# A change to a kernel

A Trainium2 kernel in raw Bass. Each change is traced through the code before it is run; then its result is given, and at the end why.

## The inputs

From the reference program:

~~~python
kernel_name = 'mk_vit_tower_cls_d1_tok_img512_r4_51b2c3'
~~~

The reference program's inputs, by name, type and shape:

~~~text
x: float32 [64, 3, 96, 96]
cls_tok: float32 [1, 1, 128]
L0_tok_w: float32 [128, 768]
L0_tok_b: float32 [128]
L0_attn_Wq: float32 [128, 128]
L0_attn_Wk: float32 [128, 128]
L0_attn_Wv: float32 [128, 128]
L0_attn_Wb: float32 [8, 128]
L0_attn_mixing: float32 [8, 128]
L0_attn_Wd: float32 [128, 128]
L0_attn_bd: float32 [128]
L0_ffn_g1: float32 [128, 8]
L0_ffn_g2: float32 [8, 128, 8]
L0_ffn_W1: float32 [8, 8, 128, 256]
L0_ffn_b1: float32 [8, 8, 256]
L0_ffn_W2: float32 [8, 8, 256, 128]
L0_ffn_b2: float32 [8, 8, 128]
~~~

## The kernel

This version passes the check below. Parts that the changes do not touch are left out, as marked.

~~~python
from contextlib import ExitStack
import concourse.bass as bass
from concourse import mybir
P = 128
IMAGES = 64
PATCHES = 36
TOK = PATCHES + 1
D = 128
K_CHUNKS = 3 * 16 * 16 // P
HEADS = 8
DH = D // HEADS
T = IMAGES * TOK
TILES = -(-T // P)
TP = TILES * P
LAST = T - (TILES - 1) * P
GROUP = 8
GROUPS_OF_IMAGES = IMAGES // GROUP
GP = GROUP * PATCHES
GT = GROUP * TOK
PAIRS = IMAGES // 2
PT = 2 * TOK
HS = HEADS * TOK
NG = 8
NE = 8
EXPERTS = NG * NE
HID = 2 * D
PICKS = 4
EXPERT_TILES = T * PICKS // P + EXPERTS
SLOTS = EXPERT_TILES * P
RING = 6
SPLITS = 3
EPS = 1e-5
SCALE = (D / HEADS) ** -0.5
MID = T // 2
LOW = -3.0e38
C_TOKW = 0
C_Q = C_TOKW + K_CHUNKS * P
C_K = C_Q + D
C_V = C_K + D
C_D = C_V + D
C_R = C_D + D
C_B = C_R + NG + EXPERTS
# ... lines 43 to 47 left out
C_ALL = C_BD + 1
# ... lines 49 to 53 left out
FP16 = mybir.dt.float16
I32 = mybir.dt.int32
ds = bass.ds
def build(nc, patches, small, w1_dram, w2_dram, b2_dram, out):
    assert T * PICKS % P == 0 and EXPERT_TILES % RING == 0 and PAIRS % 2 == 0 and GROUPS_OF_IMAGES % 2 == 0
    with ExitStack() as ctx:
# ... lines 60 to 63 left out
        bank = [ctx.enter_context(nc.psum_tensor(f"bank{i}", [P, 512], F32)) for i in range(8)]
# ... lines 65 to 67 left out
        w1 = sb("w1", [P, EXPERTS * HID])
        w2 = sb("w2", [P, EXPERTS * HID])
        b2 = sb("b2", [EXPERTS, D])
        wp = sb("wp", [P, C_ALL])
# ... lines 72 to 74 left out
        earlier = sb("earlier", [P, P], BF16)
        ones_b = sb("ones_b", [P, P], BF16)
        ones_f = sb("ones_f", [P, EXPERTS])
        eps = sb("eps", [P, 1])
        iota8 = sb("iota8", [P, NE])
        iota_slot = sb("iota_slot", [P, P], FP16)
        iota_tile = sb("iota_tile", [P, EXPERT_TILES], FP16)
        tile_no = sb("tile_no", [P, 2])
        tok_val = sb("tok_val", [P, TILES])
# ... lines 84 to 87 left out
        def at(shape, dt=F32):
            n = 1
            for s in shape[1:]:
                n *= s
            words = n if dt in (F32, I32) else -(-n // 2)
            a = arena[0:shape[0], used[0]:used[0] + words]
            used[0] += words
            assert used[0] <= arena_words, used[0]
            if dt != F32:
                a = a.bitcast(dt)
            if len(shape) > 2:
                names = "abcd"[:len(shape) - 1]
                a = a.rearrange("p (" + " ".join(names) + ") -> p " + " ".join(names),
                                **{k: s for k, s in zip(names, shape[1:])})
            return a
        xnT = at([P, T])
        qT = at([P, TP])
        kT = at([P, T])
        used_ab = used[0]
        x_sb = w2[:, 0:K_CHUNKS * GP * GROUPS_OF_IMAGES].rearrange("p (g c n) -> p g c n", c=K_CHUNKS, n=GP)
        bias_parts = w1[0:HEADS, 0:SPLITS * T // 2].bitcast(BF16).rearrange("p (s t) -> p s t", s=SPLITS)
        squares = at([P, GT])
        spread = at([P, GT])
        inv = at([P, GT])
        cb_f = at([HEADS, GT])
        cb_r = at([HEADS, GT])
        cb_m = at([HEADS, GT])
# ... lines 115 to 117 left out
        km = at([P, 2, 2, HS])
        bias_row = at([SPLITS, 2, HEADS * PT], BF16)
        v_sb = at([P, 2, 2, D])
        e_sb = at([P, 2, HEADS, 64])
        top = at([P, 2, HEADS])
        total = at([P, 2, HEADS])
        inv_total = at([P, 2, HEADS])
# ... lines 125 to 127 left out
        ctxT = sb("ctxT", [P, PT])
# ... lines 129 to 136 left out
        tile_expert = at([1, 2 * P], I32)
# ... lines 138 to 165 left out
        cmp = at([P, EXPERTS])
        e_col = at([P, 2])
        pos_f = at([P, TILES, PICKS])
# ... lines 169 to 176 stand in the diff
        xgT = at([P, 2, P])
        hid = at([P, 2, HID])
        hidT = at([P, 2, 2, P])
        y_sb = at([P, RING, D])
        used[0] = used_c
        pos_now = at([P, 2, PICKS], I32)
        y_got = at([P, 2, PICKS, D])
        c_now = at([P, 2, 2, EXPERTS])
        cT = at([EXPERTS, 2, P])
        acc = at([P, 2, D])
        S = {n: sem(n) for n in """
# ... lines 188 to 194 stand in the diff
            route gap_ready exp_ready mask_ready rank_mm c_ready share_ready step_c ecol_ready erow_mm tiles_known
            onehot_done table_mm table_done rank_read
            idx_copied x_turned xT_done hidden_mm hidden_done hidden_turned relu_done y_mm y_done
            pos_copied c_copied c_turned cT_done b2_mm base_done acc_step acc_done""".split()}
        gathered = [sem(f"gathered{r}") for r in range(RING)]
        y_stored = [sem(f"y_stored{r}") for r in range(RING)]
# ... lines 201 to 205 left out
        def steps(eng, n, lag, step, ahead=0):
            first = (lag + 3) // 2 * 2
            last = n - ahead - (n - ahead - first) % 2
            for i in range(first):
                step(i, i % 2, i, n)
            if last > first:
                with_loop(eng, first, last, 2, lambda i: (step(i, 0, None, n), step(i + 1, 1, None, n)))
            for i in range(last, n + lag):
                step(i, i % 2, i, n)
        def with_loop(eng, a, b, stride, body):
            with eng.Fori(a // stride, b // stride, 1) as n:
                body(n * stride)
        def live(known, lag, n):
# ... lines 219 to 224 stand in the diff
            sp.dma_start(wp[:, :], small).then_inc(S["small_loaded"], 16)
            for g in range(2):
                sp.dma_start(x_sb[:, g], patches[g]).then_inc(x_loaded[g], 16)
            with sp.Fori(1, GROUPS_OF_IMAGES // 2, 1) as turn:
                g = turn * 2
                for r in range(2):
                    sp.wait_ge(x_loaded[r], g * 8)
# ... lines 232 to 252 stand in the diff
            with sp.Fori(0, (TILES - 1) // 2, 1) as turn:
                i = turn * 2
                store_xn(i, 0)
                store_xn(i + 1, 1)
            store_xn(TILES - 1, 0)
# ... lines 258 to 264 stand in the diff
                i = turn * 2
                for r in range(2):
                    sp.wait_ge(S["acc_done"], i + r + 1)
                    sp.dma_start(rows[ds((i + r) * P, P)], acc[:, r]).then_inc(out_stored[r], 16)
            sp.wait_ge(S["acc_done"], TILES)
            sp.dma_start(rows[(TILES - 1) * P:T], acc[0:LAST, 0]).then_inc(out_stored[0], 16)
            sp.wait_ge(out_stored[0], 16 * (TILES // 2 + 1))
            sp.wait_ge(out_stored[1], 16 * (TILES // 2))
        @block.gpsimd
        def _(pool):
# ... lines 275 to 295 left out
            g.iota(tok_val[:, 0:TILES - 1], pattern=[[P, TILES - 1]], base=-MID, channel_multiplier=1,
                   allow_small_or_imprecise_dtypes=True)
# ... lines 298 to 321 stand in the diff
                n_c[0] += 1
                ins.then_inc(S["step_c"], 1)
# ... lines 324 to 342 left out
            def gather(j, r, again):
# ... lines 344 to 346 left out
                g.indirect_dma_start(xg[:, r], None, xn_dram, bass.IndirectOffsetOnAxis(idx_now[:, r:r + 1], 0)
                                     ).then_inc(gathered[r], 16)
# ... lines 349 to 354 left out
            for r in range(RING):
                pool.wait_ge(y_stored[r], 16 * (EXPERT_TILES // RING))
# ... lines 357 to 370 left out
        @block.scalar
        def _(act):
# ... lines 373 to 420 stand in the diff
                             ).then_inc(S["h_rowed"], 1)
            steps(act, TILES, 0, rows_of_h)
            act.wait_ge(S["var_ready"], 1)
            s.activation(sd2, var2, ACT.Sqrt, bias=eps[:, :]).then_inc(S["spread2_done"], 1)
            def rows_of_xn(i, r, known, n):
                act.wait_ge(S["xn_turned"], i + 1)
                if past(known, 2):
                    act.wait_ge(S["logit_mm"], i - 1)
                s.activation(xnT2[:, r], bank[2 + r][:, 0:P], ACT.Copy).then_inc(S["xnT_done"], 1)
            steps(act, TILES, 0, rows_of_xn)
# ... lines 431 to 452 stand in the diff
            def biases(i, r, known, n):
                if live(known, 0, n):
                    if past(known, 2):
# ... lines 456 to 461 left out
                    s.activation(cT[:, r], bank[r][0:EXPERTS, 0:P], ACT.Copy).then_inc(S["cT_done"], 1)
            steps(act, TILES, 0, biases)
        @block.tensor
        def _(pe):
# ... lines 466 to 515 stand in the diff
                        last = t.matmul(scores, ones_b[0:SPLITS, 0:64],
                                        bias_row[:, r].rearrange("s (h a t) -> s h a t", h=HEADS, a=2)[:, :, a],
# ... lines 518 to 548 stand in the diff
                            last = t.matmul(bank[4 + h % 2][64 * a:64 * a + TOK, (h // 2) * DH:(h // 2 + 1) * DH],
# ... lines 550 to 561 stand in the diff
                if past(known, 2):
                    pe.wait_ge(S["h_rowed"], i - 1)
# ... lines 564 to 583 left out
            for k in range(len(rank)):
                n = min(per, regions - k * per)
                t.matmul(rank[k][:, 0:n * EXPERTS], earlier[:, :], seen[:, k * per:k * per + n], start=True, stop=False,
                         skip_group_check=True)
            for j in range(TILES):
                for k in range(len(rank)):
                    a, b = max(j + 1, k * per), min(regions, (k + 1) * per)
                    if a < b:
                        last = t.matmul(rank[k][:, (a - k * per) * EXPERTS:(b - k * per) * EXPERTS], ones_b[:, :],
                                        seen[:, j].unsqueeze(1).to_broadcast([P, b - a, EXPERTS]),
                                        start=False, stop=(j == TILES - 1), skip_group_check=True)
            last.then_inc(S["rank_mm"], 1)
            pe.wait_ge(S["ecol_ready"], 1)
# ... lines 597 to 657 stand in the diff
                if past(known, 2):
                    pe.wait_ge(S["cT_done"], i - 1)
# ... lines 660 to 666 left out
        def _(dve):
            v = nc.vector
            dve.wait_ge(S["small_loaded"], 16)
            dve.wait_ge(S["consts_made"], 1)
            v.tensor_copy(hT[:, 0:T].rearrange("p (b t) -> p b t", t=TOK)[:, :, 0],
# ... lines 672 to 737 stand in the diff
                    last.then_inc(S["xs_copied"], 1)
                    dve.wait_ge(S["exped"], p + 1)
                    v.tensor_reduce(total[:, r], e_sb[:, r, :, 0:TOK], AX.X, ALU.add
                                    ).then_inc(S["summed"], 1)
# ... lines 742 to 762 stand in the diff
                        dve.wait_ge(S["h_turned"], i - 1)
                    v.tensor_copy(hs[:, r], hT[:, ds(i * P, P)]).then_inc(S["hs_copied"], 1)
                if live(known, 1, n):
# ... lines 766 to 775 left out
            v.tensor_scalar(mean2, mean2, 0.5, None, ALU.mult).then_inc(S["var_step"], 1)
# ... lines 777 to 779 left out
            v.tensor_scalar(var2, var2, 1.0 / D, None, ALU.mult).then_inc(S["var_ready"], 1)
# ... lines 781 to 831 left out
            v.tensor_tensor(gap[:, 1], best[:, 1, 1], best[:, 1, 0], ALU.subtract).then_inc(S["gap_ready"], 1)
# ... lines 833 to 847 left out
            for a in range(2):
                for b in range(2):
                    sh2 = share[:, 1, b, :].rearrange("p (i a) -> p i a", a=2)[:, :, a]
                    last = v.tensor_tensor(wk[:, :, a, b], share[:, 0, a, 0:TILES], sh2, ALU.mult)
# ... lines 852 to 869 left out
            for k in range(-(-TILES // per)):
                n = min(per, TILES - k * per)
                last = v.tensor_tensor(prod[:, k * per:k * per + n].rearrange("p i g e -> p i (g e)"),
# ... lines 873 to 892 left out
            link(v.tensor_copy(hi_f, hi_i))
            link(v.scalar_tensor_tensor(out=lo_f, in0=hi_f, scalar=-float(P), in1=pos_f, op0=ALU.mult, op1=ALU.add))
# ... lines 895 to 912 stand in the diff
            dve.wait_ge(S["c_ready"], 1)
            def idx_copy(j, slot):
# ... lines 915 to 934 stand in the diff
            with dve.Fori(2, EXPERT_TILES // RING - 1, 1) as it:
                for slot in range(RING):
                    expert(it * RING + slot, slot % 2, None, EXPERT_TILES, slot, it)
            for j in range(EXPERT_TILES - RING, EXPERT_TILES + 3):
                expert(j, j % 2, j, EXPERT_TILES, j % RING, j // RING)
            for r in range(RING):
                dve.wait_ge(y_stored[r], 16 * (EXPERT_TILES // RING))
            def pos_copy(i, r):
                v.tensor_copy(pos_now[:, r], pos_i[:, ds(i, 1)].rearrange("p i k -> p (i k)")).then_inc(S["pos_copied"], 1)
            pos_copy(0, 0)
            pos_copy(1, 1)
            def combine(i, r, known, n):
# ... lines 947 to 952 left out
                dve.wait_ge(y_fetched[r], (i - r) * 8 * PICKS + 16 * PICKS)
                for k in range(PICKS):
                    ins = v.scalar_tensor_tensor(out=acc[:, r], in0=y_got[:, r, k],
                                                 scalar=weight[:, ds(i, 1), k], in1=acc[:, r], op0=ALU.mult, op1=ALU.add)
                    if k < PICKS - 1:
                        ins.then_inc(S["acc_step"], 1)
                        dve.wait_ge(S["acc_step"], i * (PICKS - 1) + k + 1)
# ... lines 960 to 971 left out
def kernel(x, cls_tok, L0_tok_w, L0_tok_b, L0_attn_Wq, L0_attn_Wk, L0_attn_Wv, L0_attn_Wb, L0_attn_mixing, L0_attn_Wd,
# ... lines 973 to 985 left out
        a(L0_tok_b).reshape(D, 1), a(cls_tok).reshape(D, 1), a(L0_attn_bd).reshape(D, 1)], axis=1)
    w1 = a(L0_ffn_W1).reshape(EXPERTS, D, HID).transpose(1, 0, 2).reshape(D, EXPERTS * HID)
    w2 = a(L0_ffn_W2).reshape(EXPERTS, 2, P, D).transpose(2, 0, 1, 3).reshape(P, EXPERTS * HID)
# ... lines 989 to 997 left out
~~~

## The check

Each version is built for the chip and then run in the instruction-level simulator with its race detector on. The run must end, and the outputs must be finite and agree with the reference within bounds. A version can fail by a data race, a semaphore race, a deadlock, NaN or inf, wrong values, a read of memory that it has not written, or a refusal by the build. The simulator fills memory that was never written with NaN and refuses most reads of bytes that still belong to an earlier tile.

## Change 1, to the kernel above

~~~diff
--- before.py
+++ after.py
@@ -169,8 +169,8 @@
         hi_i = at([P, TILES, PICKS], I32)
         hi_f = at([P, TILES, PICKS])
         lo_f = at([P, TILES, PICKS])
-        onehot_slot = at([P, PICKS, P], FP16)
-        onehot_tile = at([P, PICKS, EXPERT_TILES], FP16)
+        onehot_slot = at([P, 2, PICKS, P], FP16)
+        onehot_tile = at([P, 2, PICKS, EXPERT_TILES], FP16)
         used[0] = used_c
         idx_now = at([P, RING], I32)
         xg = at([P, RING, D])
@@ -188,7 +188,8 @@
             small_loaded b2_loaded w1_loaded w2_loaded bias_stored xn_stored_a xn_stored_b out_stored_a out_stored_b
             x_loaded_a x_loaded_b bias_loaded_a bias_loaded_b
             identity_made consts_made pool_step cls_placed
-            embed_mm h_placed center_mm squared var_mm spread_done inv_done xn_done qk_mm q_done k_done bias_split split_step
+            embed_mm h_placed center_mm squared var_mm spread_done inv_done xn_done qk_mm q_done k_done
+            bias_scaled high_done high_left middle_done middle_left bias_split
             xs_copied qs_copied km_done score_mm v_mm v_done maxed lessened exped summed inverted probs_done
             probs_turned pT_done context_mm ctx_copied context_turned ctxT_done project_mm h_added pads_done
             hs_copied h_turned h_rowed stat_done var_step var_ready spread2_done inv2_done xn_rowed xn_turned xnT_done logit_mm logit_done
@@ -219,6 +220,33 @@
             return known is None or 0 <= known - lag < n
         def past(known, m):
             return known is None or known >= m
+        def ahead_by_lag(eng, lags):
+            for name, lag in lags.items():
+                eng.sem_inc(S[name], lag)
+        def expert_steps(eng, step, lags):
+            deep = max(lags)
+            low = min(lags)
+            def turn_of(j0, known):
+                if known is None or known >= RING:
+                    count = RING + deep - low
+                    _, e = nc.values_load_multi_w_load_instructions(
+                        tile_expert[0:1, ds(j0 - deep, count)], engines=(eng.engine,), min_val=0, max_val=EXPERTS - 1)
+                    first = -deep
+                elif known == 0:
+                    count = RING - low
+                    _, e = nc.values_load_multi_w_load_instructions(
+                        tile_expert[0:1, 0:count], engines=(eng.engine,), min_val=0, max_val=EXPERTS - 1)
+                    first = 0
+                for slot in range(RING):
+                    k = None if known is None else known + slot
+                    if k is not None and k >= EXPERT_TILES + deep:
+                        break
+                    mine = [e[slot - lag - first] if 0 <= slot - lag - first < len(e) else None for lag in lags]
+                    step(j0 + slot, slot % 2, k, EXPERT_TILES, *mine)
+            turn_of(0, 0)
+            with eng.Fori(1, EXPERT_TILES // RING, 1) as it:
+                turn_of(it * RING, None)
+            turn_of(EXPERT_TILES, EXPERT_TILES)
         block = ctx.enter_context(nc.Block())
         @block.sync
         def _(sp):
@@ -232,21 +260,26 @@
                     sp.dma_start(x_sb[:, ds(g + r, 1)], patches[ds(g + r, 1)].rearrange("g p c n -> p g c n")
                                  ).then_inc(x_loaded[r], 16)
             sp.dma_start(b2[:, :], b2_dram).then_inc(S["b2_loaded"], 16)
-            sp.wait_ge(S["bias_split"], GROUPS_OF_IMAGES)
+            sp.wait_ge(S["bias_split"], GROUPS_OF_IMAGES + 2)
             for s in range(SPLITS):
                 sp.dma_start(bias_dram[s], bias_parts[:, s]).then_inc(S["bias_stored"], 16)
             sp.wait_ge(S["bias_stored"], 16 * SPLITS)
+            pieces = PAIRS // 2
+            piece = EXPERTS * HID // pieces
+            def load_weights(k):
+                sp.dma_start(w1[:, ds(k * piece, piece)], w1_dram[:, ds(k * piece, piece)]).then_inc(S["w1_loaded"], 16)
+                sp.dma_start(w2[:, ds(k * piece, piece)], w2_dram[:, ds(k * piece, piece)]).then_inc(S["w2_loaded"], 16)
             for r in range(2):
                 sp.dma_start(bias_row[:, r].rearrange("s (h t) -> s h t", h=HEADS),
                              bias_dram[:, :, r * PT:(r + 1) * PT]).then_inc(bias_loaded[r], 16)
-            sp.dma_start(w1[:, :], w1_dram).then_inc(S["w1_loaded"], 16)
-            sp.dma_start(w2[:, :], w2_dram).then_inc(S["w2_loaded"], 16)
+            load_weights(0)
             with sp.Fori(1, PAIRS // 2, 1) as turn:
                 p = turn * 2
                 for r in range(2):
                     sp.wait_ge(S["score_mm"], p + r - 1)
                     sp.dma_start(bias_row[:, r].rearrange("s (h t) -> s h t", h=HEADS),
                                  bias_dram[:, :, ds((p + r) * PT, PT)]).then_inc(bias_loaded[r], 16)
+                load_weights(turn)
             def store_xn(i, r):
                 sp.wait_ge(S["xn_rowed"], i + 1)
                 sp.dma_start(xn_dram[ds(i * P, P)], xn_row[:, r]).then_inc(xn_stored[r], 16)
@@ -258,7 +291,7 @@
             with sp.Fori(0, EXPERT_TILES // RING, 1) as turn:
                 j = turn * RING
                 for r in range(RING):
-                    sp.wait_ge(S["y_done"], j + r + 1)
+                    sp.wait_ge(S["y_done"], j + r + 1 + 3)
                     sp.dma_start(y_dram[ds((j + r) * P, P)], y_sb[:, r]).then_inc(y_stored[r], 16)
             rows = out.rearrange("b s d -> (b s) d")
             with sp.Fori(0, (TILES - 1) // 2, 1) as turn:
@@ -298,24 +331,25 @@
             g.iota(tok_val[0:LAST, TILES - 1:TILES], pattern=[[P, 1]], base=(TILES - 1) * P - MID, channel_multiplier=1,
                    allow_small_or_imprecise_dtypes=True).then_inc(S["consts_made"], 1)
             mix = wp[:, C_MIX:C_MIX + HEADS].unsqueeze(2).to_broadcast([P, HEADS, TOK])
+            def mix_keys(p, r):
+                for a in range(2):
+                    last = g.tensor_tensor(
+                        km[:, r, a].rearrange("p (h s) -> p h s", h=HEADS),
+                        kT[:, ds(p * PT + a * TOK, TOK)].unsqueeze(1).to_broadcast([P, HEADS, TOK]), mix, ALU.mult)
+                last.then_inc(S["km_done"], 1)
+            pool.wait_ge(S["bias_split"], GROUPS_OF_IMAGES + 2)
+            pool.wait_ge(S["k_done"], GROUPS_OF_IMAGES + 2)
+            mix_keys(0, 0)
             def attend(p, r, known, n):
-                if live(known, 0, n):
-                    if known == 0:
-                        pool.wait_ge(S["k_done"], GROUPS_OF_IMAGES)
-                        pool.wait_ge(S["bias_split"], GROUPS_OF_IMAGES)
-                    if past(known, 2):
-                        pool.wait_ge(S["score_mm"], p - 1)
-                    for a in range(2):
-                        last = g.tensor_tensor(
-                            km[:, r, a].rearrange("p (h s) -> p h s", h=HEADS),
-                            kT[:, ds(p * PT + a * TOK, TOK)].unsqueeze(1).to_broadcast([P, HEADS, TOK]), mix, ALU.mult)
-                    last.then_inc(S["km_done"], 1)
-                if live(known, 1, n):
-                    pool.wait_ge(S["inverted"], p)
-                    e = e_sb[:, 1 - r, :, 0:TOK]
-                    g.tensor_tensor(e, e, inv_total[:, 1 - r].unsqueeze(2).to_broadcast([P, HEADS, TOK]), ALU.mult
-                                    ).then_inc(S["probs_done"], 1)
-            steps(pool, PAIRS, 1, attend)
+                if known is None or known + 1 < n:
+                    if past(known, 1):
+                        pool.wait_ge(S["score_mm"], p)
+                    mix_keys(p + 1, 1 - r)
+                pool.wait_ge(S["inverted"], p + 1)
+                e = e_sb[:, r, :, 0:TOK]
+                g.tensor_tensor(e, e, inv_total[:, r].unsqueeze(2).to_broadcast([P, HEADS, TOK]), ALU.mult
+                                ).then_inc(S["probs_done"], 1)
+            steps(pool, PAIRS, 0, attend, ahead=1)
             pool.wait_ge(S["share_ready"], 1)
             n_c = [0]
             def link(ins):
@@ -373,48 +407,44 @@
             s = nc.scalar
             act.wait_ge(S["small_loaded"], 16)
             act.wait_ge(S["consts_made"], 1)
+            ahead_by_lag(act, {"spread_done": 1, "q_done": 2})
             def embed(i, r, known, n):
                 if live(known, 0, n):
                     act.wait_ge(S["embed_mm"], i + 1)
                     s.activation(hT[:, ds(i * GT, GT)].rearrange("p (b t) -> p b t", t=TOK)[:, :, 1:TOK],
                                  bank[0][:, 0:GP].rearrange("p (b t) -> p b t", t=PATCHES), ACT.Identity,
                                  bias=wp[:, C_TOKB:C_TOKB + 1]).then_inc(S["h_placed"], 1)
-                if live(known, 1, n):
-                    act.wait_ge(S["var_mm"], i)
-                    if past(known, 2):
-                        act.wait_ge(S["inv_done"], i - 1)
-                    s.activation(spread, bank[3][:, 0:GT], ACT.Sqrt, bias=eps[:, :]).then_inc(S["spread_done"], 1)
                 if live(known, 2, n):
-                    act.wait_ge(S["qk_mm"], i - 1)
+                    act.wait_ge(S["qk_mm"], i + 1)
                     s.activation(qT[:, ds((i - 2) * GT, GT)], bank[4][:, 0:GT], ACT.Copy, scale=SCALE
                                  ).then_inc(S["q_done"], 1)
+                if live(known, 1, n):
+                    act.wait_ge(S["var_mm"], i + 1)
+                    s.activation(spread, bank[3][:, 0:GT], ACT.Sqrt, bias=eps[:, :]).then_inc(S["spread_done"], 1)
                 if live(known, 0, n):
                     act.wait_ge(S["center_mm"], i + 1)
                     s.activation(squares, bank[1 + r][:, 0:GT], ACT.Square).then_inc(S["squared"], 1)
             steps(act, GROUPS_OF_IMAGES, 2, embed)
+            ahead_by_lag(act, {"v_done": 1, "pT_done": 1, "ctxT_done": 3})
             def attend(p, r, known, n):
-                if live(known, 0, n):
-                    act.wait_ge(S["lessened"], p + 1)
-                    s.activation(e_sb[:, r, :, 0:TOK], e_sb[:, r, :, 0:TOK], ACT.Exp).then_inc(S["exped"], 1)
+                if live(known, 3, n):
+                    act.wait_ge(S["context_turned"], p + 1)
+                    s.activation(ctxT[:, :].rearrange("p (a t) -> p a t", a=2),
+                                 bank[6][:, 0:P].rearrange("p (a t) -> p a t", a=2)[:, :, 0:TOK], ACT.Copy
+                                 ).then_inc(S["ctxT_done"], 1)
                 if live(known, 1, n):
-                    act.wait_ge(S["v_mm"], p)
-                    if past(known, 3):
-                        act.wait_ge(S["context_mm"], p - 2)
+                    act.wait_ge(S["v_mm"], p + 1)
                     s.activation(v_sb[:, 1 - r], bank[2][:, 0:2 * D].rearrange("p (a d) -> p a d", a=2), ACT.Copy
                                  ).then_inc(S["v_done"], 1)
-                    act.wait_ge(S["probs_turned"], p)
+                    act.wait_ge(S["probs_turned"], p + 1)
                     s.activation(pT[:, 1 - r],
                                  bank[3][:, :].rearrange("p (h a t) -> p h a t", h=4, a=2)[:, :, :, 0:TOK],
                                  ACT.Copy).then_inc(S["pT_done"], 1)
-                if live(known, 3, n):
-                    act.wait_ge(S["context_turned"], p - 2)
-                    if past(known, 4):
-                        act.wait_ge(S["project_mm"], p - 3)
-                    s.activation(ctxT[:, :].rearrange("p (a t) -> p a t", a=2),
-                                 bank[6][:, 0:P].rearrange("p (a t) -> p a t", a=2)[:, :, 0:TOK], ACT.Copy
-                                 ).then_inc(S["ctxT_done"], 1)
+                if live(known, 0, n):
+                    act.wait_ge(S["lessened"], p + 1)
+                    s.activation(e_sb[:, r, :, 0:TOK], e_sb[:, r, :, 0:TOK], ACT.Exp).then_inc(S["exped"], 1)
             steps(act, PAIRS, 3, attend)
-            act.wait_ge(S["h_added"], PAIRS)
+            act.wait_ge(S["h_added"], PAIRS + 3)
             def rows_of_h(i, r, known, n):
                 act.wait_ge(S["h_turned"], i + 1)
                 s.activation(h_tok[:, ds(i, 1)].rearrange("p i d -> p (i d)"), bank[r][:, 0:P], ACT.Copy
@@ -431,22 +461,18 @@
             act.wait_ge(S["gap_ready"], 1)
             s.activation(egap, gap, ACT.Exp).then_inc(S["exp_ready"], 1)
             act.wait_ge(S["tiles_known"], 1)
-            def expert(j, r, known, n):
+            ahead_by_lag(act, {"relu_done": 2})
+            def expert(j, r, known, n, e):
                 if live(known, 0, n):
                     act.wait_ge(S["x_turned"], j + 1)
-                    if past(known, 2):
-                        act.wait_ge(S["hidden_mm"], j - 1)
                     s.activation(xgT[:, r], bank[r][:, 0:P], ACT.Copy).then_inc(S["xT_done"], 1)
                 if live(known, 2, n):
-                    e = act.value_load(tile_expert[0:1, ds(j - 2, 1)], min_val=0, max_val=EXPERTS - 1)
-                    act.wait_ge(S["hidden_turned"], j - 1)
-                    if past(known, 4):
-                        act.wait_ge(S["y_mm"], j - 3)
+                    act.wait_ge(S["hidden_turned"], j + 1)
                     for half in range(2):
                         last = s.activation(hidT[:, r, half], bank[4 + r][:, half * P:half * P + P], ACT.Relu,
                                             bias=wp[:, ds(C_B1 + 2 * e + half, 1)])
                     last.then_inc(S["relu_done"], 1)
-            steps(act, EXPERT_TILES, 2, expert)
+            expert_steps(act, expert, [2])
             act.wait_ge(S["c_ready"], 1)
             for r in range(RING):
                 act.wait_ge(y_stored[r], 16 * (EXPERT_TILES // RING))
@@ -466,50 +492,39 @@
             t = nc.tensor
             pe.wait_ge(S["small_loaded"], 16)
             pe.wait_ge(S["consts_made"], 1)
+            ahead_by_lag(pe, {"var_mm": 1, "qk_mm": 2})
+            pe.wait_ge(S["cls_placed"], 1)
             def embed(i, r, known, n):
                 if live(known, 0, n):
                     pe.wait_ge(x_loaded[r], (i - r) * 8 + 16)
-                    if past(known, 1):
-                        pe.wait_ge(S["h_placed"], i)
                     for c in range(K_CHUNKS):
                         last = t.matmul(bank[0][:, 0:GP], wp[:, C_TOKW + c * P:C_TOKW + (c + 1) * P],
                                         x_sb[:, ds(i, 1), c].rearrange("p g n -> p (g n)"),
                                         start=(c == 0), stop=(c == K_CHUNKS - 1))
                     last.then_inc(S["embed_mm"], 1)
+                if live(known, 2, n):
+                    pe.wait_ge(S["xn_done"], i)
+                    xn = xnT[:, ds((i - 2) * GT, GT)]
+                    t.matmul(bank[4][:, 0:GT], wp[:, C_Q:C_Q + D], xn, start=True, stop=True)
+                    t.matmul(bank[5][:, 0:GT], wp[:, C_K:C_K + D], xn, start=True, stop=True)
+                    t.matmul(bank[6][0:HEADS, 0:GT], wp[:, C_B:C_B + HEADS], xn, start=True, stop=True
+                             ).then_inc(S["qk_mm"], 1)
                 if live(known, 1, n):
                     pe.wait_ge(S["squared"], i)
-                    if past(known, 2):
-                        pe.wait_ge(S["spread_done"], i - 1)
                     t.matmul(bank[3][:, 0:GT], average[:, :], squares, start=True, stop=True).then_inc(S["var_mm"], 1)
-                if live(known, 2, n):
-                    pe.wait_ge(S["xn_done"], i - 1)
-                    if past(known, 3):
-                        pe.wait_ge(S["q_done"], i - 2)
-                        pe.wait_ge(S["k_done"], i - 2)
-                        pe.wait_ge(S["bias_split"], i - 2)
-                    xg_ = xnT[:, ds((i - 2) * GT, GT)]
-                    t.matmul(bank[4][:, 0:GT], wp[:, C_Q:C_Q + D], xg_, start=True, stop=True)
-                    t.matmul(bank[5][:, 0:GT], wp[:, C_K:C_K + D], xg_, start=True, stop=True)
-                    t.matmul(bank[6][0:HEADS, 0:GT], wp[:, C_B:C_B + HEADS], xg_, start=True, stop=True
-                             ).then_inc(S["qk_mm"], 1)
                 if live(known, 0, n):
                     pe.wait_ge(S["h_placed"], i + 1)
-                    if past(known, 2):
-                        pe.wait_ge(S["xn_done"], i - 1)
-                    else:
-                        pe.wait_ge(S["cls_placed"], 1)
                     t.matmul(bank[1 + r][:, 0:GT], center[:, :], hT[:, ds(i * GT, GT)], start=True, stop=True
                              ).then_inc(S["center_mm"], 1)
             steps(pe, GROUPS_OF_IMAGES, 2, embed)
-            pe.wait_ge(S["q_done"], GROUPS_OF_IMAGES)
-            pe.wait_ge(S["k_done"], GROUPS_OF_IMAGES)
+            pe.wait_ge(S["q_done"], GROUPS_OF_IMAGES + 2)
+            pe.wait_ge(S["k_done"], GROUPS_OF_IMAGES + 2)
+            ahead_by_lag(pe, {"v_mm": 1, "probs_turned": 1, "context_mm": 2, "context_turned": 3, "project_mm": 3})
             def attend(p, r, known, n):
                 if live(known, 0, n):
                     pe.wait_ge(S["qs_copied"], p + 1)
                     pe.wait_ge(S["km_done"], p + 1)
                     pe.wait_ge(bias_loaded[r], (p - r) * 8 + 16)
-                    if past(known, 2):
-                        pe.wait_ge(S["lessened"], p - 1)
                     for a in range(2):
                         scores = bank[r][64 * a:64 * a + 64, 0:HS]
                         t.matmul(scores, qs[:, r, a], km[:, r, a], start=True, stop=False)
@@ -518,31 +533,26 @@
                                         start=False, stop=True)
                     last.then_inc(S["score_mm"], 1)
                 if live(known, 3, n):
-                    pe.wait_ge(S["ctx_copied"], p - 2)
-                    if past(known, 4):
-                        pe.wait_ge(S["ctxT_done"], p - 3)
+                    pe.wait_ge(S["ctx_copied"], p)
                     t.transpose(bank[6][:, 0:P], ctx_sb[:, :], ident[:, :]).then_inc(S["context_turned"], 1)
+                if live(known, 2, n):
+                    pe.wait_ge(S["pT_done"], p)
                 if live(known, 1, n):
                     pe.wait_ge(S["xs_copied"], p)
-                    if past(known, 2):
-                        pe.wait_ge(S["v_done"], p - 1)
                     for a in range(2):
                         last = t.matmul(bank[2][:, a * D:(a + 1) * D], xs[:, 1 - r, a],
                                         wp[:, C_V:C_V + D], start=True, stop=True)
                     last.then_inc(S["v_mm"], 1)
                     pe.wait_ge(S["probs_done"], p)
-                    if past(known, 2):
-                        pe.wait_ge(S["pT_done"], p - 1)
-                    if past(known, 3):
-                        pe.wait_ge(S["ctx_copied"], p - 2)
                     for h in range(0, HEADS, 2):
                         last = t.transpose(bank[3][:, h * 64:h * 64 + P],
                                            e_sb[:, 1 - r, h:h + 2].rearrange("p h s -> p (h s)"), ident[:, :])
                     last.then_inc(S["probs_turned"], 1)
+                if live(known, 3, n):
+                    pe.wait_ge(S["ctxT_done"], p + 1)
+                    t.matmul(bank[7][:, 0:PT], wp[:, C_D:C_D + D], ctxT[:, :], start=True, stop=True
+                             ).then_inc(S["project_mm"], 1)
                 if live(known, 2, n):
-                    if known is not None and known > n:
-                        pe.wait_ge(S["pT_done"], p - 1)
-                        pe.wait_ge(S["ctx_copied"], p - 2)
                     for a in range(2):
                         for h in range(HEADS):
                             o = 64 * (h % 2)
@@ -550,12 +560,6 @@
                                             pT[o:o + TOK, r, h // 2, a],
                                             v_sb[o:o + TOK, r, a, h * DH:(h + 1) * DH], start=True, stop=True)
                     last.then_inc(S["context_mm"], 1)
-                if live(known, 3, n):
-                    pe.wait_ge(S["ctxT_done"], p - 2)
-                    if past(known, 4):
-                        pe.wait_ge(S["h_added"], p - 3)
-                    t.matmul(bank[7][:, 0:PT], wp[:, C_D:C_D + D], ctxT[:, :], start=True, stop=True
-                             ).then_inc(S["project_mm"], 1)
             steps(pe, PAIRS, 3, attend)
             def rows_of_h(i, r, known, n):
                 pe.wait_ge(S["hs_copied"], i + 1)
@@ -597,61 +601,43 @@
             for c in range(2):
                 last = t.matmul(bank[3][0:1, c * P:(c + 1) * P], e_col[:, c:c + 1], ident[:, :], start=True, stop=True)
             last.then_inc(S["erow_mm"], 1)
-            def table(i, first, final, known):
+            def table(i, r, known, n):
+                pe.wait_ge(S["onehot_done"], i + 1)
                 for k in range(PICKS):
-                    pe.wait_ge(S["onehot_done"], i * PICKS + k + 1)
-                    t.matmul(bank[4][:, 0:EXPERT_TILES], onehot_slot[:, k], onehot_tile[:, k],
-                             start=(first and k == 0), stop=(final and k == PICKS - 1), skip_group_check=True
-                             ).then_inc(S["table_mm"], 1)
-            table(0, True, False, 0)
-            with pe.Fori(1, TILES - 1, 1) as i:
-                table(i, False, False, None)
-            table(TILES - 1, False, True, TILES - 1)
-            pe.wait_ge(S["w1_loaded"], 16)
-            pe.wait_ge(S["w2_loaded"], 16)
+                    last = t.matmul(bank[4][:, 0:EXPERT_TILES], onehot_slot[:, r, k], onehot_tile[:, r, k],
+                                    start=(known == 0 and k == 0), stop=(known == n - 1 and k == PICKS - 1),
+                                    skip_group_check=True)
+                last.then_inc(S["table_mm"], 1)
+            steps(pe, TILES, 0, table)
+            pe.wait_ge(S["w1_loaded"], 16 * (PAIRS // 2))
+            pe.wait_ge(S["w2_loaded"], 16 * (PAIRS // 2))
             pe.wait_ge(S["tiles_known"], 1)
             pe.wait_ge(S["table_done"], 1)
-            def expert(j, r, known, n, slot):
-                if live(known, 0, n):
-                    pe.wait_ge(gathered[slot], (j - slot) * 16 // RING + 16 if known is not None else ring_value(j, slot))
-                    if past(known, 2):
-                        pe.wait_ge(S["xT_done"], j - 1)
+            ahead_by_lag(pe, {"hidden_mm": 1, "hidden_turned": 2, "y_mm": 3})
+            expert_slot = [0]
+            def expert(j, r, known, n, e1, e3):
+                slot = expert_slot[0] % RING
+                expert_slot[0] += 1
+                if live(known, 0, n):
+                    pe.wait_ge(gathered[slot], 16 if known is not None else (j - slot) // RING * 16 + 16)
                     t.transpose(bank[r][:, 0:P], xg[:, slot], ident[:, :]).then_inc(S["x_turned"], 1)
                 if live(known, 1, n):
-                    e = pe.value_load(tile_expert[0:1, ds(j - 1, 1)], min_val=0, max_val=EXPERTS - 1)
                     pe.wait_ge(S["xT_done"], j)
-                    if past(known, 3):
-                        pe.wait_ge(S["hidden_done"], j - 2)
-                    t.matmul(bank[3 - r][:, 0:HID], xgT[:, 1 - r], w1[:, ds(e * HID, HID)], start=True, stop=True
+                    t.matmul(bank[3 - r][:, 0:HID], xgT[:, 1 - r], w1[:, ds(e1 * HID, HID)], start=True, stop=True
                              ).then_inc(S["hidden_mm"], 1)
                 if live(known, 2, n):
-                    pe.wait_ge(S["hidden_done"], j - 1)
-                    if past(known, 4):
-                        pe.wait_ge(S["relu_done"], j - 3)
+                    pe.wait_ge(S["hidden_done"], j)
                     for half in range(2):
                         last = t.transpose(bank[4 + r][:, half * P:half * P + P], hid[:, r, half * P:half * P + P],
                                            ident[:, :])
                     last.then_inc(S["hidden_turned"], 1)
                 if live(known, 3, n):
-                    e = pe.value_load(tile_expert[0:1, ds(j - 3, 1)], min_val=0, max_val=EXPERTS - 1)
-                    pe.wait_ge(S["relu_done"], j - 2)
-                    if past(known, 5):
-                        pe.wait_ge(S["y_done"], j - 4)
+                    pe.wait_ge(S["relu_done"], j)
                     for half in range(2):
                         last = t.matmul(bank[7 - r][:, 0:D], hidT[:, 1 - r, half],
-                                        w2[:, ds(e * HID + half * D, D)], start=(half == 0), stop=(half == 1))
+                                        w2[:, ds(e3 * HID + half * D, D)], start=(half == 0), stop=(half == 1))
                     last.then_inc(S["y_mm"], 1)
-            def ring_value(j, slot):
-                return round_of[0] * 16 + 16
-            round_of = [None]
-            for j in range(RING):
-                expert(j, j % 2, j, EXPERT_TILES, j % RING)
-            with pe.Fori(1, EXPERT_TILES // RING, 1) as it:
-                round_of[0] = it
-                for slot in range(RING):
-                    expert(it * RING + slot, slot % 2, None, EXPERT_TILES, slot)
-            for j in range(EXPERT_TILES, EXPERT_TILES + 3):
-                expert(j, j % 2, j, EXPERT_TILES, j % RING)
+            expert_steps(pe, expert, [1, 3])
             pe.wait_ge(S["b2_loaded"], 16)
             def biases(i, r, known, n):
                 pe.wait_ge(S["c_copied"], i + 1)
@@ -672,66 +658,57 @@
                           wp[:, C_CLS:C_CLS + 1].to_broadcast([P, IMAGES])).then_inc(S["cls_placed"], 1)
             v.memset(hT[:, T:TP], 0.0)
             v.memset(qT[:, T:TP], 0.0).then_inc(S["pads_done"], 1)
+            ahead_by_lag(dve, {"inv_done": 1, "xn_done": 1, "k_done": 2, "bias_scaled": 2, "high_done": 2,
+                               "high_left": 2, "middle_done": 2, "middle_left": 2, "bias_split": 2})
             def embed(i, r, known, n):
+                if live(known, 2, n):
+                    dve.wait_ge(S["qk_mm"], i + 1)
+                    v.tensor_copy(kT[:, ds((i - 2) * GT, GT)], bank[5][:, 0:GT]).then_inc(S["k_done"], 1)
+                    def part(n_):
+                        return bias_parts[:, n_, ds((i - 2) * GT, GT)]
+                    v.tensor_scalar(cb_f, bank[6][0:HEADS, 0:GT], SCALE, None, ALU.mult).then_inc(S["bias_scaled"], 1)
+                    dve.wait_ge(S["bias_scaled"], i + 1)
+                    v.tensor_copy(part(0), cb_f).then_inc(S["high_done"], 1)
+                    dve.wait_ge(S["high_done"], i + 1)
+                    v.tensor_tensor(cb_r, cb_f, part(0), ALU.subtract).then_inc(S["high_left"], 1)
+                    dve.wait_ge(S["high_left"], i + 1)
+                    v.tensor_copy(part(1), cb_r).then_inc(S["middle_done"], 1)
+                    dve.wait_ge(S["middle_done"], i + 1)
+                    v.tensor_tensor(cb_m, cb_r, part(1), ALU.subtract).then_inc(S["middle_left"], 1)
+                    dve.wait_ge(S["middle_left"], i + 1)
+                    v.tensor_copy(part(2), cb_m).then_inc(S["bias_split"], 1)
                 if live(known, 1, n):
-                    dve.wait_ge(S["spread_done"], i)
-                    if past(known, 2):
-                        dve.wait_ge(S["xn_done"], i - 1)
+                    dve.wait_ge(S["spread_done"], i + 1)
                     v.reciprocal(inv, spread).then_inc(S["inv_done"], 1)
-                    dve.wait_ge(S["inv_done"], i)
-                    dve.wait_ge(S["center_mm"], i)
+                    dve.wait_ge(S["inv_done"], i + 1)
                     v.tensor_tensor(xnT[:, ds((i - 1) * GT, GT)], bank[2 - r][:, 0:GT], inv, ALU.mult
                                     ).then_inc(S["xn_done"], 1)
-                if live(known, 2, n):
-                    dve.wait_ge(S["qk_mm"], i - 1)
-                    v.tensor_copy(kT[:, ds((i - 2) * GT, GT)], bank[5][:, 0:GT]).then_inc(S["k_done"], 1)
-                    done = (i - 2) * 5
-                    if past(known, 3):
-                        dve.wait_ge(S["bias_split"], i - 2)
-                    def part(n_):
-                        return bias_parts[:, n_, ds((i - 2) * GT, GT)]
-                    v.tensor_scalar(cb_f, bank[6][0:HEADS, 0:GT], SCALE, None, ALU.mult).then_inc(S["split_step"], 1)
-                    dve.wait_ge(S["split_step"], done + 1)
-                    v.tensor_copy(part(0), cb_f).then_inc(S["split_step"], 1)
-                    dve.wait_ge(S["split_step"], done + 2)
-                    v.tensor_tensor(cb_r, cb_f, part(0), ALU.subtract).then_inc(S["split_step"], 1)
-                    dve.wait_ge(S["split_step"], done + 3)
-                    v.tensor_copy(part(1), cb_r).then_inc(S["split_step"], 1)
-                    dve.wait_ge(S["split_step"], done + 4)
-                    v.tensor_tensor(cb_m, cb_r, part(1), ALU.subtract).then_inc(S["split_step"], 1)
-                    dve.wait_ge(S["split_step"], done + 5)
-                    v.tensor_copy(part(2), cb_m).then_inc(S["bias_split"], 1)
             steps(dve, GROUPS_OF_IMAGES, 2, embed)
-            dve.wait_ge(S["q_done"], GROUPS_OF_IMAGES)
+            dve.wait_ge(S["q_done"], GROUPS_OF_IMAGES + 2)
             dve.wait_ge(S["pads_done"], 1)
-            def copies(p, r, again):
-                if again:
-                    dve.wait_ge(S["score_mm"], p - 1)
+            def copies(p, r):
                 for a in range(2):
                     last = v.tensor_copy(qs[:, r, a], qT[:, ds(p * PT + a * TOK, 64)])
                 last.then_inc(S["qs_copied"], 1)
             dve.wait_ge(S["squared"], GROUPS_OF_IMAGES)
-            dve.wait_ge(S["var_mm"], GROUPS_OF_IMAGES)
-            dve.wait_ge(S["bias_split"], GROUPS_OF_IMAGES)
+            dve.wait_ge(S["var_mm"], GROUPS_OF_IMAGES + 1)
+            dve.wait_ge(S["bias_split"], GROUPS_OF_IMAGES + 2)
             v.memset(xs.rearrange("p r a t -> p (r a t)"), 0.0)
             v.memset(e_sb.rearrange("p r h s -> p (r h s)"), 0.0).then_inc(S["pads_done"], 1)
             dve.wait_ge(S["pads_done"], 2)
-            copies(0, 0, False)
+            copies(0, 0)
+            ahead_by_lag(dve, {"h_added": 3, "ctx_copied": 2})
             def attend(p, r, known, n):
                 if live(known, 0, n):
                     if known is None or known + 1 < n:
-                        copies(p + 1, 1 - r, known is None or known >= 1)
+                        copies(p + 1, 1 - r)
                     dve.wait_ge(S["score_mm"], p + 1)
                     sc = bank[r][:, 0:HS].rearrange("p (h s) -> p h s", h=HEADS)
                     e = e_sb[:, r, :, 0:TOK]
                     v.tensor_reduce(top[:, r], sc, AX.X, ALU.max).then_inc(S["maxed"], 1)
                     dve.wait_ge(S["maxed"], p + 1)
-                    if past(known, 2):
-                        dve.wait_ge(S["probs_turned"], p - 1)
                     v.tensor_tensor(e, sc, top[:, r].unsqueeze(2).to_broadcast([P, HEADS, TOK]), ALU.subtract
                                     ).then_inc(S["lessened"], 1)
-                    if past(known, 2):
-                        dve.wait_ge(S["v_mm"], p - 1)
                     for a in range(2):
                         last = v.tensor_copy(xs[:, r, a].rearrange("p (o t) -> p o t", o=2)[:, :, 0:TOK],
                                              xnT[:, ds(p * PT + a * TOK, TOK)].unsqueeze(1).to_broadcast([P, 2, TOK]))
@@ -742,21 +719,19 @@
                     dve.wait_ge(S["summed"], p + 1)
                     v.reciprocal(inv_total[:, r], total[:, r]).then_inc(S["inverted"], 1)
                 if live(known, 3, n):
-                    dve.wait_ge(S["project_mm"], p - 2)
+                    dve.wait_ge(S["project_mm"], p + 1)
                     hp = hT[:, ds((p - 3) * PT, PT)]
                     v.scalar_tensor_tensor(out=hp, in0=bank[7][:, 0:PT], scalar=wp[:, C_BD:C_BD + 1], in1=hp,
                                            op0=ALU.add, op1=ALU.add).then_inc(S["h_added"], 1)
                 if live(known, 2, n):
-                    dve.wait_ge(S["context_mm"], p - 1)
-                    if past(known, 3):
-                        dve.wait_ge(S["context_turned"], p - 2)
+                    dve.wait_ge(S["context_mm"], p + 1)
                     for o in range(2):
                         last = v.tensor_copy(
                             ctx_sb[:, :].rearrange("p (h o d) -> p h o d", o=2, d=DH)[:, :, o],
                             bank[4 + o][:, 0:D // 2].rearrange("p (h d) -> p h d", d=DH))
                     last.then_inc(S["ctx_copied"], 1)
             steps(dve, PAIRS, 3, attend, ahead=1)
-            dve.wait_ge(S["h_added"], PAIRS)
+            dve.wait_ge(S["h_added"], PAIRS + 3)
             def rows_of_h(i, r, known, n):
                 if live(known, 0, n):
                     if past(known, 2):
@@ -895,18 +870,16 @@
             dve.wait_ge(S["erow_mm"], 1)
             v.tensor_scalar(tile_expert, bank[3][0:1, 0:2 * P], float(EXPERTS - 1), None, ALU.min
                             ).then_inc(S["tiles_known"], 1)
-            def one_hots(i, again):
+            def one_hots(i, r, known, n):
+                if past(known, 2):
+                    dve.wait_ge(S["table_mm"], i - 1)
                 for k in range(PICKS):
-                    if again:
-                        dve.wait_ge(S["table_mm"], (i - 1) * PICKS + k + 1)
-                    v.tensor_scalar(onehot_slot[:, k], iota_slot[:, :],
-                                    lo_f[:, ds(i, 1), k], None, ALU.is_equal)
-                    v.tensor_scalar(onehot_tile[:, k], iota_tile[:, :], hi_f[:, ds(i, 1), k],
-                                    tok_val[:, ds(i, 1)], ALU.is_equal, ALU.mult).then_inc(S["onehot_done"], 1)
-            one_hots(0, False)
-            with dve.Fori(1, TILES, 1) as i:
-                one_hots(i, True)
-            dve.wait_ge(S["table_mm"], TILES * PICKS)
+                    v.tensor_scalar(onehot_slot[:, r, k], iota_slot[:, :], lo_f[:, ds(i, 1), k], None, ALU.is_equal)
+                    last = v.tensor_scalar(onehot_tile[:, r, k], iota_tile[:, :], hi_f[:, ds(i, 1), k],
+                                           tok_val[:, ds(i, 1)], ALU.is_equal, ALU.mult)
+                last.then_inc(S["onehot_done"], 1)
+            steps(dve, TILES, 0, one_hots)
+            dve.wait_ge(S["table_mm"], TILES)
             v.tensor_scalar(slot_token, bank[4][:, 0:EXPERT_TILES], float(MID), None, ALU.add
                             ).then_inc(S["table_done"], 1)
             dve.wait_ge(S["table_done"], 1)
@@ -915,20 +888,19 @@
                 v.tensor_copy(idx_now[:, slot:slot + 1], slot_token[:, ds(j, 1)]).then_inc(S["idx_copied"], 1)
             for j in range(RING):
                 idx_copy(j, j)
+            ahead_by_lag(dve, {"hidden_done": 1, "y_done": 3})
             def expert(j, r, known, n, slot, it):
                 if live(known, 1, n):
-                    dve.wait_ge(S["hidden_mm"], j)
-                    if past(known, 3):
-                        dve.wait_ge(S["hidden_turned"], j - 2)
+                    dve.wait_ge(S["hidden_mm"], j + 1)
                     v.tensor_copy(hid[:, 1 - r], bank[3 - r][:, 0:HID]).then_inc(S["hidden_done"], 1)
                     if known is None or known - 1 + RING < n:
                         back = (slot - 1) % RING
                         idx_copy(j - 1 + RING, back)
                 if live(known, 3, n):
-                    dve.wait_ge(S["y_mm"], j - 2)
                     back = (slot - 3) % RING
                     if past(known, RING + 3):
                         dve.wait_ge(y_stored[back], 16 * (it if slot >= 3 else it - 1))
+                    dve.wait_ge(S["y_mm"], j + 1)
                     v.tensor_copy(y_sb[:, back], bank[7 - r][:, 0:D]).then_inc(S["y_done"], 1)
             for j in range(2 * RING):
                 expert(j, j % 2, j, EXPERT_TILES, j % RING, j // RING)
~~~

### Trace

1. The hunks in order.
 - `onehot_slot`, `onehot_tile`: two-deep.
 - Semaphores: `split_step` becomes five named ones.
 - `ahead_by_lag` pre-increments; `expert_steps` batches `tile_expert` loads.
 - Sync: shifted counts, and w1/w2 in 16 pieces.
 - Pool: `mix_keys` one pair ahead, `probs_done` in its own step.
 - Scalar: embed, attend and expert reordered, back waits dropped.
 - Tensor: the same over banks 0-7, and `table` by `steps`.
 - Vector: the same, grouped one-hots, shifted `hidden_done` and `y_done`.

2. Constants: T = 64*37 = 2368, TILES = 19, EXPERT_TILES = 74+64 = 138, PAIRS = 32, groups = 8. `steps` with lag 2 peels 0..3, lag 3 peels 0..5, lag 0 peels 0..1. For `table`, last = 19-(17%2) = 18, so i=18 is known and gets the stop flag.

3. Shifted counts. `xn_done` starts at 1; PE at i=2 waits 2, which is xn(0). `ctx_copied` starts at 2; PE at p=3 waits 3, which is ctx(0). `relu_done` starts at 2; PE at j=3 waits 3, which is relu(0). `y_done` starts at 3; sync waits j+r+4. Final waits are G+2, G+1 and PAIRS+3. Each threshold lies above the lag, so the early increment alone meets none of them.

4. Embed, PE step i: embed(i), qk(i-2), var(i-1), center(i). Does qk(i-2) overwrite banks 4-6 while group i-3 is being read? `wait_ge(S["xn_done"], i)` means xn(i-2), which DVE issues in step i-1 after k and bias(i-3). It also follows `spread_done`(i-2), issued by scalar after q(i-3). In the tail, qk(7) at i=9 waits for xn(7), issued at DVE step 8 after bias(6). The order holds. `spread` is safe because var(i-1) follows the wait for xn(i-2); `inv` and `cb_m` are safe because qk(i-2) follows xn(i-2), which follows bias_split(i-3). The single `squares` buffer is protected by scalar's `var_mm` wait before the next Square.

5. Attend, PE step p: score(p), ctx transpose(p-3), v(p-1), probability transposes(p-1), project(p-3), context(p-2). score(p) reuses the bank read by lessened(p-2); PE waited for xs_copied(p-2) in step p-1, behind that read. v(p-1) and the bank 3 transposes follow pT_done(p-2), which is behind v_done(p-2). context(p-2) follows ctx_copied(p-3). project(p-3) reuses bank 7: h_added(p-4) comes before ctx copy(p-3) in DVE step p-1, and PE waited for that copy. At p=34, ctx copy(31) ran in DVE step 33 after h_added(30), so this tail closes too.

6. Attend, the other engines. Pool writes km for p+1 after score(p-1) through `wait_ge(S["score_mm"], p)`. DVE writes e_sb and xs for p after score(p), which PE completes after the step p-1 readers; the Trainium skill's TensorE page says MATMULs complete in program order. v_sb and pT for p-1 likewise follow v_mm(p-1) and context(p-3). No cycle appears: every awaited item was issued earlier in the same step or in a previous one.

7. Weights: piece = 64*256/16 = 1024 columns, pieces 0..15. PE waits for 256 on each semaphore, the full total, so intermediate counts are harmless. The aliases `x_sb` and `bias_parts` are finished by the `bias_split` and `bias_stored` waits before piece 0.

8. One-hots: slot r at i=2 waits for table_mm 1, which is table(0). The two arrays add 256+276 words, 2128 bytes. The arena size is in left-out lines, so the total cannot be formed.

9. `expert_steps`: scalar takes 4, 6, 6 loads; PE takes 5, 8, 8. On PE the loop indices are slot+2 (at most 7) and slot, both in range. The last load covers tiles 135..142 of 256. `(j - slot) // RING * 16 + 16` divides an expression; the printed lines do not show whether the builder accepts this, so nothing rests on it.

10. Expert, PE step j: x(j), hidden(j-1), turned(j-2), y(j-3). Bank r closes by xT_done(j-2), awaited in step j-1. Bank 3-r closes by hidden_done(j-3), and bank 4+r by relu_done(j-4), both awaited in step j-1. xgT and hidT writes follow x_turned(j) and hidden_turned(j-2), behind their old readers on PE.

11. Bank 7-r: y(j-3) overwrites what y copy(j-5) reads. The removed line was `pe.wait_ge(S["y_done"], j - 4)`. What replaces it? DVE issues y copy(j-5) in step j-2 and hid copy(j-2) in step j-1. PE in step j waits `hidden_done` >= j, with count j-1, which is hid copy(j-2). At j=50 that is hid copy(48) in DVE step 49, behind y copy(45) in step 48. The middle holds.

12. The tail of that chain. At j=139, `hidden_done` >= 139 means hid copy(137), issued in DVE step 138; y(136) needs y copy(134) from step 137. That holds. At j=140, `live(known, 2, n)` is 138 < 138, false, so PE has no `hidden_done` wait. y(137) writes bank 7-0 = 7, last written by y(135) and read by y copy(135) in DVE step 138. In that step the hid copy comes first, then `v.tensor_copy(y_sb[:, back], bank[7 - r][:, 0:D])`. The most PE knows of DVE is hid copy(137), issued before this read.

13. Can another path order it? The only wait at j=140 is `relu_done` >= 140, relu(137). Scalar reached it through hidden_turned(137), which PE issued after hidden_done(137). That leads back to the hid copy ahead of the bank 7 read. xT_done and the gathers are older, and the y_done increment for tile 135 goes to sync, which signals PE nowhere in the printed lines. The read of bank 7 and the matmul into it are unordered. The Trainium skill's PSUM page warns that a TensorE write and a VectorE access in one bank and quadrant need a semaphore, whatever the usual timing.

14. Ranking: the bank 7 pair is missing an edge on every schedule, although the copy would usually finish in time. Space and the expression division are possible but unshown. The forecast is a data race reported near the last expert tile, between the DVE read of y(135) and the matmul of y(137).

Verdict before the run: it fails with a data race (chance of passing: 14 in 100).

### Result

The version failed with a data race.

~~~text
PsumBankConflict: PSUM bank conflict (core 0): PE WRITE(bank7) and the earlier DVE READ(bank7) both use PSUM bank 7, partitions 0-31, and nothing orders them: the earlier instruction is DVE instruction #1148 and engine PE is only synchronized with DVE instructions through #1147.
Prior Instruction I-3680 : DVE TensorCopy wait:S[y_mm]>=139 out=[dt.float32@arena_set+8064:[[14400, 128], [1, 128]]] in=[dt.float32@bank7_set:[[512, 128], [1, 128]]]  update:S[y_done]++1
Current Instruction I-2499 :  PE Matmult out=[dt.float32@bank7_set:[[512, 128], [1, 128]]] in=[dt.float32@w2_set:R[PE_tmp_2497][[16384, 128], [1, 128]], dt.float32@arena_set+7424:[[14400, 128], [1, 128]]] start_tensor_calc=True stop_tensor_calc=False tile_size=(128, 128) tile_position=(0, 0) 
~~~

## Trying a fix

Steps 12 and 13 found this: I-2499 is y(137) writing bank7 at j=140, and I-3680, whose `y_mm` wait of 139 marks DVE step 138, copies y(135). PE knows DVE only through #1147, one short of #1148. One `y_done` wait must return there.

~~~diff
--- before.py
+++ after.py
@@ -634,4 +634,6 @@
                 if live(known, 3, n):
                     pe.wait_ge(S["relu_done"], j)
+                    if known == n + 2:
+                        pe.wait_ge(S["y_done"], j - 1)
                     for half in range(2):
                         last = t.matmul(bank[7 - r][:, 0:D], hidT[:, 1 - r, half],
~~~

`y_done` starts at 3, so 139 is reached by the copy of tile 135, the 136th, which closes bank 7. That copy needs only y(135), issued two PE steps earlier, and an old store, so no cycle forms. The remaining increments follow the counted ones on DVE. At j=139 `hidden_done` still covers bank 6. The remaining risk is the bias and combine phase, partly left out, which the failing run had not reached. Chance of passing: 90 in 100.

The patched version passed the check.

The run confirms that waiting for `y_done` at j=140 gives the missing order; it tested that one guarded wait, and not on a chip. The patch cures the fault and gives up only the overlap of y(137) with the copy of tile 135. In the forecast, "needs only y(135)" is false: in DVE order the copy also follows hid copy(137), which waits for hidden(137) of PE step 138. Copying y before hid on DVE would be another place to mend.

## Why change 1 failed

The rule comes from the Trainium skill's PSUM page: a bank and quadrant shared by two engines needs semaphore order, and a collision raises an error and can give wrong data. Before the change, `pe.wait_ge(S["y_done"], j - 4)` gave that order in the drain steps too, counting 136 copies from zero at j=140. A chip could be harmed: the DVE copy also waits for `y_stored[back]`, so a slow store can delay it towards the matmul.

The trace in hindsight. The forecast of the failure was right, by the right cause, and steps 12 and 13 decided it. One clause of step 13 is too wide: sync does signal PE in the printed lines, through loads such as `x_loaded` and `w1_loaded`. No such signal follows its wait for tile 135 and reaches PE before y(137), so the conclusion stands. Step 1 is also wrong to say that the scalar engine's `expert` was reordered: its two stages keep their order, and so do the stages of PE's `expert` and of DVE's `attend`, which the step calls the same. Steps 8 and 9 left open the arena size and the builder's handling of `(j - slot) // RING * 16 + 16`. The patched version keeps both and passed, so neither stops the build or the simulated run. The trace named no second fault, and the run showed none.

To carry over. When a back wait is dropped because another stage's wait implies it, check the drain steps where `live` turns that stage off. There, compare the last instruction that the writing engine knows to be finished with the last reader of the reused bank or buffer.
